# A change to a kernel

A Trainium2 kernel in raw Bass. Each change is traced through the code before it is run; then its result is given, and at the end why.

## The inputs

From the reference program:

~~~python
kernel_name = 'mk_gnn_resnorm_d4_gnn_r16_9bc49c'
~~~

The reference program's inputs, by name, type and shape:

~~~text
x: float32 [3125, 128]
src: int32 [50000]
dst: int32 [50000]
edge_attr_128: float32 [50000, 128]
edge_weight: float32 [50000]
L0_gnn_W1: float32 [128, 128]
L0_gnn_b1: float32 [128]
L0_gnn_W2: float32 [128, 128]
L0_gnn_b2: float32 [128]
L0_gnn_W3: float32 [128, 128]
L0_gnn_b3: float32 [128]
L1_gnn_weight_l: float32 [128, 128]
L1_gnn_weight_r: float32 [128, 128]
L1_gnn_att: float32 [1, 4, 32]
L1_gnn_bias: float32 [128]
L2_gnn_W_f: float32 [384, 128]
L2_gnn_b_f: float32 [128]
L2_gnn_W_s: float32 [384, 128]
L2_gnn_b_s: float32 [128]
L3_gnn_conv_W: float32 [10, 128, 128]
L3_gnn_conv_b: float32 [10, 128]
L3_gnn_ln_g: float32 [10, 128]
L3_gnn_ln_b: float32 [10, 128]
L3_gnn_res_W: float32 [128, 128]
L3_gnn_res_b: float32 [128]
L3_gnn_res_g: float32 [128]
L3_gnn_res_beta: float32 [128]
~~~

## The kernel

This version passes the check below. Parts that the changes do not touch are left out, as marked.

~~~python
import numpy as np
import concourse.bass as bass
from concourse import mybir
F32 = mybir.dt.float32
I32 = mybir.dt.int32
BF16 = mybir.dt.bfloat16
F32R = mybir.dt.float32r
ALU = mybir.AluOpType
ACT = mybir.ActivationFunctionType
AX = mybir.AxisListType
N = 3125
E = 50000
D = 128
# ... lines 14 to 58 left out
def constants(nc, c):
    s_c = c["sems"].take("constants_step")
    with nc.Block() as block:
        @block.gpsimd
# ... lines 63 to 92 left out
def edge_lanes(nc, c, d, x_src, x_dst, x_w, x, columns):
    from contextlib import ExitStack
    with ExitStack() as ctx:
        def sb(name, shape, dt=F32):
            return ctx.enter_context(nc.sbuf_tensor(name, shape, dt))
        def pb(name, shape, dt=F32):
            return ctx.enter_context(nc.psum_tensor(name, shape, dt))
# ... lines 100 to 134 left out
        earlier = c["dinv_b"][:, 2560:2688]
# ... lines 136 to 155 left out
        block = ctx.enter_context(nc.Block())
        @block.sync
# ... lines 158 to 165 left out
        @block.scalar
# ... lines 167 to 178 left out
        @block.gpsimd
# ... lines 180 to 218 left out
        @block.tensor
# ... lines 220 to 251 left out
        @block.vector
        def _(dve):
# ... lines 254 to 266 left out
            o.link(vec.tensor_tensor(node[:, 0, :, :], node[:, 1, :, :], own[:, 0, :].unsqueeze(2).to_broadcast([128, GC, G]), ALU.add))
# ... lines 268 to 314 left out
def build_adjacency(nc, c, d, stage, ly):
    from contextlib import ExitStack
    with ExitStack() as ctx:
        def sb(name, shape, dt=F32):
            return ctx.enter_context(nc.sbuf_tensor(name, shape, dt))
# ... lines 320 to 336 left out
        acc = ctx.enter_context(nc.psum_tensor("adjacency_sum", [128, BANKS, 512], F32))
        xacc = ctx.enter_context(nc.psum_tensor("extra_adjacency_sum", [128, 512], F32))
        xps = ctx.enter_context(nc.psum_tensor("extra_psum", [128, 512], F32))
# ... lines 340 to 351 left out
        block = ctx.enter_context(nc.Block())
# ... lines 353 to 356 left out
        @block.gpsimd
# ... lines 358 to 376 left out
        @block.vector
        def _(dve):
# ... lines 379 to 392 left out
            for n, (b, j, u) in enumerate(units):
# ... lines 394 to 396 left out
                if n not in byact:
                    vec.tensor_tensor(ohr[:, k, 0:m, 0:T], c["ramp"][:, 0:T].unsqueeze(1).to_broadcast([128, m, T]),
                                      tab[:, 0, g0:g0 + m].unsqueeze(2).to_broadcast([128, m, T]), ALU.is_equal)
# ... lines 400 to 428 left out
        @block.tensor
# ... lines 430 to 469 left out
        @block.scalar
# ... lines 471 to 511 left out
        @block.sync
# ... lines 513 to 526 left out
def shared_tensors(nc):
    def sb(name, shape, dt=F32):
        return nc.alloc_sbuf_tensor(name, shape, dt)
    return {
# ... lines 531 to 536 left out
        "att_by_head": sb("att_by_head", [128, HEADS]),
# ... lines 538 to 545 left out
HEADS, HF = 4, 32
SLOPE = 0.2
LOG_EXP = "natural_log_exp_and_others"
def scope(nc, stack):
    def sb(name, shape, dt=F32):
        return stack.enter_context(nc.sbuf_tensor(name, shape, dt))
    def pb(name, shape, dt=F32):
        return stack.enter_context(nc.psum_tensor(name, shape, dt))
# ... lines 554 to 558 left out
PQ = 4
# ... lines 560 to 565 left out
class EdgePath:
# ... lines 567 to 576 left out
        self.after = sb("pairs_up_to_tile", [NS - 1, 1])
# ... lines 578 to 595 left out
    def loads(self, act):
        cut, mid = 128 * 128 * (UTL - 1), 128 * (E // 128)
        act.wait_ge(self.s_pad, 1)
        for row, x, sem in ((self.dst_i, self.x_dst, self.s_ld), (self.src_i, self.x_src, self.s_ls)):
            act.dma_start(row[:, 0:UTL - 1, :], x[0:cut].rearrange("(t p e) -> p t e", p=128, e=128)).then_inc(sem, 16)
            act.dma_start(row[0:FULL, UTL - 1, :], x[cut:mid].rearrange("(p e) -> p e", e=128)).then_inc(sem, 16)
            act.dma_start(row[FULL:FULL + 1, UTL - 1, 0:LAST], x[mid:E].unsqueeze(0)).then_inc(sem, 16)
# ... lines 603 to 611 left out
    def pool(self, pool):
# ... lines 613 to 629 left out
        o.link(g.affine_select(out=by_head[:, :], in_=by_head[:, :], compare_op=ALU.is_ge, fill=0.0, base=0,
                               pattern=[[-HF, HEADS]], channel_multiplier=1))
        o.link(g.affine_select(out=by_head[:, :], in_=by_head[:, :], compare_op=ALU.is_ge, fill=0.0, base=HF - 1,
                               pattern=[[HF, HEADS]], channel_multiplier=-1))
# ... lines 634 to 736 left out
class Layers:
    def __init__(self, nc, c, ctx, tag, weights, vectors, norm, ring=None):
# ... lines 739 to 751 left out
    def take_weights(self):
        self.s_w = self.c["sems"].take(self.tag + "_weights_loaded")
# ... lines 754 to 763 left out
    def load_layer(self, eng, l):
        eng.dma_start(self.w[:, l, :], self.weights[l]).then_inc(self.s_w, 16)
        for r, v in enumerate(self.vectors):
            eng.dma_start(self.rows[r * self.L + l:r * self.L + l + 1, :], v[l].unsqueeze(0)).then_inc(self.s_w, 16)
# ... lines 768 to 862 left out
class NodesNorm:
    def __init__(self, nc, c, ctx, other, out):
# ... lines 865 to 870 left out
        self.spread = sb("out_square_sum", [T, 2, WIDE])
# ... lines 872 to 889 left out
    def scalar(self, act, j):
# ... lines 891 to 898 left out
        self.nc.scalar.activation(self.scale[:, j % 2, 0:k], self.spread[:, j % 2, 0:k], ACT.Ln, bias=self.eps[0:T, 0:1], scale=1.0 / D).then_inc(self.s_ln, 1)
# ... lines 900 to 904 left out
    def vector(self, dve, j):
# ... lines 906 to 912 left out
        vec.scalar_tensor_tensor(rows, self.total[:, j % 2, 0:k].unsqueeze(2).to_broadcast([T, k, D]), -1.0 / D, turned, ALU.mult, ALU.add).then_inc(self.s_c, 1)
# ... lines 914 to 916 left out
        vec.tensor_reduce(self.spread[:, j % 2, 0:k], self.sq[:, 0:k, :], AX.X, ALU.add).then_inc(self.s_v, 1)
        dve.wait_ge(self.s_dv, j + 1)
        vec.tensor_tensor(rows, rows, self.scale[:, j % 2, 0:k].unsqueeze(2).to_broadcast([T, k, D]), ALU.mult).then_inc(self.s_o, 1)
# ... lines 920 to 926 left out
class TablesTail:
    def __init__(self, nc, c, d, ctx, norm, weights, rows, room, path):
# ... lines 929 to 934 left out
        self.s_w, self.s_m, self.s_p, self.s_r, self.s_c = (c["sems"].take("gat_" + n) for n in (
# ... lines 936 to 939 left out
    def load(self, eng):
        for k, w in enumerate(self.weights):
            eng.dma_start(self.w[:, k * D:(k + 1) * D], w).then_inc(self.s_w, 16)
    def tensor(self, pe, j):
        if j == 0:
            pe.wait_ge(self.s_w, 32)
# ... lines 946 to 1040 left out
def gcn_layers(nc, c, d, ly, tail, path=None, branch=None, nodes=None, tables=None, head=None):
# ... lines 1042 to 1044 left out
    with ExitStack() as ctx:
# ... lines 1046 to 1078 left out
        block = ctx.enter_context(nc.Block())
        @block.sync
        def _(sp):
            if tables is not None:
                sp.wait_ge(c["dinv_stored"], 16)
                sp.dma_start(c["dinv_b"][:, :], d["dinv"].unsqueeze(0).to_broadcast([128, N])).then_inc(c["dinv_loaded"], 16)
# ... lines 1085 to 1098 left out
        @block.gpsimd
# ... lines 1100 to 1104 left out
        @block.tensor
        def _(pe):
            if head is None:
                pe.wait_ge(ly.s_w, ly.loads)
# ... lines 1109 to 1190 left out
        @block.scalar
# ... lines 1192 to 1234 left out
        @block.vector
        def _(dve):
# ... lines 1237 to 1240 left out
            if head is None:
                dve.wait_ge(ly.s_w, ly.loads)
# ... lines 1243 to 1245 left out
            if norm:
# ... lines 1247 to 1250 left out
                vec.tensor_tensor(w[:, :, :], w[:, :, :], wm[:, 1, :].unsqueeze(2).to_broadcast([128, L, D]), ALU.subtract).then_inc(s_cs, 1)
# ... lines 1252 to 1256 left out
            def scale(l, b):
# ... lines 1258 to 1260 left out
                vec.tensor_tensor(h[l % 2][:, s0:s0 + k, :], hp[0:T, m % 2, 0:k, :],
                                  c["dinv_n"][:, s0:s0 + k].unsqueeze(2).to_broadcast([T, k, D]), ALU.mult).then_inc(s_hs, 1)
# ... lines 1263 to 1292 left out
                if branch is not None:
                    branch.vector(dve, n)
                if nodes is not None and n > ended:
                    nodes.vector(dve, n - ended - 1)
                if norm:
                    dve.wait_ge(s_dv, n + 1)
                    if n >= 1:
                        dve.wait_ge(s_out, n)
                    vec.scalar_tensor_tensor(yb[:, 0:cols], yk, vecs[:, l:l + 1], sq[:, 0:cols], ALU.add, ALU.mult).then_inc(s_nm, 1)
                if n >= ended:
                    if n == ended and branch is not None:
                        dve.wait_ge(branch.s_x, NSP)
                    dve.wait_ge(s_out, n + 1)
                    if tables is not None:
                        tail.vector(dve, n - ended)
                        tables.vector(dve, n - ended)
                    if nodes is not None:
                        nodes.vector_sum(dve, n - ended)
            if nodes is not None:
                nodes.vector(dve, NSP - 1)
def four(nc, eng, table, b, top):
    return nc.values_load_multi_w_load_instructions(
        table[0:1, b * PQ:(b + 1) * PQ], engines=(eng.engine,), min_val=0, max_val=top,
        skip_runtime_bounds_check_because="a pair's tile is a count of NS - 1 comparisons, its unit the pair's place less that count")[1]
SB = 16
NSB = KP // SB
PER_SB = SB // PQ
BEHIND = PER_SB + 6
BRIDGE_AT = 30
HOLD = BEHIND + 6
def attention(nc, c, d, att, rows, acc, meanwhile):
    from contextlib import ExitStack
    with ExitStack() as ctx:
        sb, pb = scope(nc, ctx)
        HW = HF + 1
        SW = HEADS * HW
        L = PQ * 128
        NL = HEADS * SB
        att_c = sb("att_column", [128, 1])
        att_bd = c["att_by_head"]
        first = sb("superblock_first_node", [T, NSB])
        others = sb("superblock_other_nodes", [T, NSB])
        breaks = sb("lane_breaks", [NL, 3, 4, 128], BF16)
        passes = sb("lane_passes", [1, NSB, 2, HEADS, SB + 1], BF16)
        xj = sb("source_rows", [128, HOLD, PQ, D])
        dr = sb("att_node_rows", [T, 4, L], BF16)
        oht = sb("att_node_onehot_t", [T, 2, L], BF16)
        far = sb("node_distance", [128, PQ, T])
        oh = sb("att_node_onehot", [128, 4, PQ, T])
        low = sb("score_terms_sloped", [128, 2, L])
        u = sb("score_terms", [128, 3, L])
        sc_e = sb("scores", [128, NL])
        up = sb("max_so_far", [NL, 128])
        lane_top = sb("lane_segment_max", [NL, 128])
        ends = sb("lane_end_max", [1, 2, HEADS, SB + 1])
        NE = HEADS * (SB + 1)
        run = sb("max_along_lanes", [1, 2, 2 * NE + 4])
        beside = sb("max_beside_lane_row", [1, 2, NL])
        side = sb("max_beside_lane", [NL, 2])
        half = sb("segment_max_left", [NL, 128])
        top = sb("segment_max", [NL, 128])
        df = sb("score_less_max", [NL, 128])
        wt = sb("weights_by_lane", [NL, 128])
        fall = sb("max_change", [1, HEADS])
        drop = sb("max_change_guarded", [1, HEADS])
        keep = sb("carried_share", [1, HEADS])
        scale = sb("carried_scale", [T, HEADS])
        msg = sb("messages", [128, 2, PQ, HEADS, HW])
        p_z = pb("score_terms_psum", [128, 2, 512])
        p_s = pb("score_psum", [128, 2, 512])
        p_x = pb("lane_psum", [128, 512])
        p_w = pb("weight_psum", [128, 512])
        p_a = pb("pair_sum_psum", [128, 2, 512])
        p_T, p_r, p_c, p_k = p_x[0:NL, 0:128], p_x[0:1, 128:128 + 2 * NL], p_x[0:NL, 384:386], p_x[0:T, 388:388 + HEADS]
        names = ("inputs_loaded", "passes_ready", "att_ready", "first_spread", "first_ready", "sums_cleared", "onehot_t", "distance", "onehot",
                 "terms_sum", "terms_sloped", "terms", "scores", "scores_copied", "scores_turned", "max_so_far", "lane_max", "ends_turned", "ends_copied", "ends_run", "beside",
                 "change", "change_guarded", "side_turned", "side_copied", "left_max", "max", "less_max", "share", "share_spread", "scale",
                 "weights_by_lane", "weights", "weights_copied", "messages", "pair_sums", "rescaled", "node_sums", "halves_added")
        (s_in, s_ps, s_at, s_fs, s_fr, s_cl, s_oht, s_far, s_oh, s_z, s_lo, s_u, s_s, s_sc, s_T, s_up, s_lt, s_r, s_rc, s_rn, s_bd,
         s_fl, s_dp, s_c, s_cc, s_hf, s_tp, s_d, s_k, s_kk, s_sl, s_x, s_w, s_wc, s_msg, s_A, s_rs, s_O, s_hv) = (c["sems"].take("att_" + n) for n in names)
# ... lines 1373 to 1379 stand in the diff
        LATE, AHEAD = NPB + 2 - BEHIND, 2
        def sums(b):
            return p_z if b >= LATE and (b - LATE) % 2 == 0 else p_a
        @block.gpsimd
        def _(pool):
            for b in range(NPB):
                if b >= HOLD:
                    pool.wait_ge(s_msg, b - HOLD + 1)
                for q in range(PQ):
                    pool.indirect_dma_start(xj[:, b % HOLD, q, :], None, d["h_r"],
                                            bass.IndirectOffsetOnAxis(ap=c["pair_src"][:, b * PQ + q:b * PQ + q + 1], axis=0)).then_inc(s_g[b % HOLD], 16)
            for b in range(NPB - HOLD, NPB):
                pool.wait_ge(s_g[b % HOLD], 16 * PQ * (b // HOLD + 1))
            for s0, n in GROUPS:
                pool.wait_ge(s_O, min(NU + s0 + n, KP))
                nc.gpsimd.tensor_tensor(acc[:, 0, s0:s0 + n, :], acc[:, 0, s0:s0 + n, :], acc[:, 1, s0:s0 + n, :], ALU.add).then_inc(s_hv, 1)
            pool.wait_ge(s_hv, len(GROUPS))
        @block.sync
        def _(sp):
            with nc.allow_non_contiguous_dma(reason="one value to a partition"):
                sp.dma_start(att_c[:, :], att.rearrange("o h f -> (h f) o")).then_inc(s_in, 16)
            for b in range(NPB):
                k, s = b % 4, b // PER_SB
                if b == BRIDGE_AT:
                    meanwhile(sp)
                if b % PER_SB == 0:
                    if s >= 3:
                        sp.wait_ge(s_d, s - 2)
                    for h in range(HEADS):
                        sp.dma_start(breaks[h * SB:(h + 1) * SB, s % 3, :, :], d["breaks"][:, s * SB:(s + 1) * SB, :].rearrange("w j e -> j w e")
                                     ).then_inc(s_bk[s % 3], 16)
                if b >= 4:
                    sp.wait_ge(s_oht, b - 3)
                sp.dma_start(dr[:, k, :], d["pair_dst"][b * PQ:(b + 1) * PQ, :].rearrange("k e -> (k e)").unsqueeze(0).to_broadcast([T, L])
                             ).then_inc(s_dr[k], 16)
            for b in range(NPB - 4, NPB):
                sp.wait_ge(s_dr[b % 4], 16 * (b // 4 + 1))
            for s in range(NSB - 3, NSB):
                sp.wait_ge(s_bk[s % 3], 16 * HEADS * (s // 3 + 1))
        @block.tensor
        def _(pe):
            def terms(b):
                tile = four(nc, pe, c["pair_tile"], b, NS - 1)
                pe.wait_ge(s_oht, b + 1)
                pe.wait_ge(s_g[b % HOLD], 16 * PQ * (b // HOLD + 1))
                if b >= 2:
                    pe.wait_ge(s_u, b - 1)
                for q in range(PQ):
                    o = p_z[:, b % 2, q * 128:(q + 1) * 128]
                    nc.tensor.matmul(o, xj[:, b % HOLD, q, :], c["ident"][:, :], start=True, stop=False, is_transpose=True)
                    for p in range(PARTS):
                        m = nc.tensor.matmul(o, rows[:, p, bass.ds(tile[q], 1), :].rearrange("r o f -> r (o f)"), oht[:, b % 2, q * 128:(q + 1) * 128],
                                             start=False, stop=p == PARTS - 1)
                m.then_inc(s_z, 1)
            def scores(b):
                s = b // PER_SB
                pe.wait_ge(s_u, b + 1)
                if s >= 2:
                    pe.wait_ge(s_sc, s - 1)
                for q in range(PQ):
                    j = b % PER_SB * PQ + q
                    m = nc.tensor.matmul(p_s[:, s % 2, j:NL:SB], u[:, b % 3, q * 128:(q + 1) * 128], att_bd[:, :], start=True, stop=True)
                m.then_inc(s_s, 1)
            def turn_scores(s):
                pe.wait_ge(s_sc, s + 1)
                if s >= 1:
                    pe.wait_ge(s_sl, s)
                nc.tensor.transpose(p_T, sc_e[:, :], c["ident"][:, :]).then_inc(s_T, 1)
            def turn_ends(s):
                pe.wait_ge(s_lt, s + 1)
                nc.tensor.matmul(p_r[:, 0:NL], lane_top[:, 127:128], c["ident"][0:NL, 0:NL], start=True, stop=True)
                nc.tensor.matmul(p_r[:, NL:2 * NL], lane_top[:, 0:1], c["ident"][0:NL, 0:NL], start=True, stop=True).then_inc(s_r, 1)
            def turn_sides(s):
                pe.wait_ge(s_bd, s + 1)
                nc.tensor.matmul(p_c[:, 0:1], beside[0:1, 0, :], c["ones"][0:1, 0:1], start=True, stop=True)
                nc.tensor.matmul(p_c[:, 1:2], beside[0:1, 1, :], c["ones"][0:1, 0:1], start=True, stop=True
                                 ).then_inc(s_c, 1)
            def weights(s):
                pe.wait_ge(s_d, s + 1)
                pe.wait_ge(s_k, s + 1)
                nc.tensor.matmul(p_k, c["ones"][0:1, 0:T], keep[:, :], start=True, stop=True).then_inc(s_kk, 1)
# ... lines 1461 to 1469 stand in the diff
                elif b >= 1:
                    pe.wait_ge(s_O, PQ * b)
                for q in range(PQ):
                    m = nc.tensor.matmul(sums(b)[0:T, q // 2, (q % 2) * SW:(q % 2 + 1) * SW], oh[:, b % 4, q, :],
                                         msg[:, b % 2, q, :, :].rearrange("p h f -> p (h f)"), start=True, stop=True)
                m.then_inc(s_A, 1)
            nc.tensor.matmul(p_x[0:T, 0:NSB], c["ones"][0:1, 0:T], c["pair_dst"][0:1, 0:KP:SB], start=True, stop=True).then_inc(s_fs, 1)
            pe.wait_ge(s_at, 1)
            pe.wait_ge(s_fr, 2)
            for i in range(NPB + BEHIND + 1):
                if at(i, 2) is not None:
                    turn_ends(at(i, 2))
                if at(i, 3) is not None:
                    turn_sides(at(i, 3))
                if 2 <= i <= NPB + 1:
                    scores(i - 2)
                if at(i, 4) is not None:
                    weights(at(i, 4))
                if at(i, 1) is not None:
                    turn_scores(at(i, 1))
                if i > BEHIND:
                    scatter(i - BEHIND - 1)
                if i < NPB:
                    terms(i)
        @block.scalar
        def _(act):
            nc.scalar.preload_act_table_set(LOG_EXP)
            def copy_weights(b):
                act.wait_ge(s_w, b // PER_SB + 1)
                if b >= 2:
                    act.wait_ge(s_A, b - 1)
                r = b % PER_SB * PQ
                nc.scalar.copy(msg[:, b % 2, :, :, HF:HW].rearrange("p q h o -> p q (h o)"), p_w[:, 0:NL].rearrange("p (h j) -> p j h", h=HEADS)[:, r:r + PQ, :]
                               ).then_inc(s_wc, 1)
            def onehots(b):
                if b >= 1:
                    act.wait_ge(s_oh, b)
                for q in range(PQ):
                    k = b * PQ + q
                    i = nc.scalar.activation(far[:, q, :], c["ramp"][:, 0:T], ACT.Abs, bias=c["pair_dst"][:, k:k + 1], scale=-1.0)
                i.then_inc(s_far, 1)
                act.wait_ge(s_far, b + 1)
                if b >= 4:
                    act.wait_ge(s_A, b - 3)
                nc.scalar.activation(oh[:, b % 4, :, :], far[:, :, :], ACT.Relu, bias=1.0, scale=-1.0).then_inc(s_oh, 1)
            def sloped(b):
                act.wait_ge(s_z, b + 1)
                if b >= 2:
                    act.wait_ge(s_u, b - 1)
                nc.scalar.activation(low[:, b % 2, :], p_z[:, b % 2, :], ACT.Copy, scale=SLOPE).then_inc(s_lo, 1)
            def copy_scores(s):
                act.wait_ge(s_s, PER_SB * (s + 1))
                if s >= 1:
                    act.wait_ge(s_T, s)
                nc.scalar.copy(sc_e[:, :], p_s[:, s % 2, 0:NL]).then_inc(s_sc, 1)
            def copy_ends(s):
                act.wait_ge(s_r, s + 1)
                if s >= 1:
                    act.wait_ge(s_dp, s)
                    nc.scalar.copy(ends[:, 0, :, 0:1], run[:, (s - 1) % 2, 0:NE].rearrange("o (h j) -> o h j", h=HEADS)[:, :, SB:SB + 1])
                nc.scalar.copy(ends[:, 0, :, 1:SB + 1], p_r[:, 0:NL].rearrange("o (h j) -> o h j", h=HEADS))
                nc.scalar.copy(ends[:, 1, :, 0:SB], p_r[:, NL:2 * NL].rearrange("o (h j) -> o h j", h=HEADS)).then_inc(s_rc, 1)
            def share(s):
                act.wait_ge(s_dp, s + 1)
                if s >= 1:
                    act.wait_ge(s_kk, s)
                nc.scalar.activation(keep[:, :], drop[:, :], ACT.Exp).then_inc(s_k, 1)
            def exponents(s):
                act.wait_ge(s_d, s + 1)
                if s >= 1:
                    act.wait_ge(s_w, s)
                nc.scalar.activation(wt[:, :], df[:, :], ACT.Exp).then_inc(s_x, 1)
            nc.scalar.activation(acc[:, :, :, :].rearrange("r w s f -> r (w s f)"), c["ramp"][0:T, 0:1].to_broadcast([T, 2 * NS * SW]), ACT.Copy, scale=0.0
                                 ).then_inc(s_cl, 1)
            act.wait_ge(s_ps, 1)
            for i in range(NPB + BEHIND):
                if at(i, 4) is not None:
                    exponents(at(i, 4))
                if at(i, 1) is not None:
                    copy_scores(at(i, 1))
                if i >= BEHIND:
                    copy_weights(i - BEHIND)
                if 1 <= i <= NPB:
                    sloped(i - 1)
                if at(i, 2) is not None:
                    copy_ends(at(i, 2))
                if at(i, 3) is not None:
                    share(at(i, 3))
                if 0 <= i - BEHIND + AHEAD < NPB:
                    onehots(i - BEHIND + AHEAD)
            nc.scalar.activation(c["h_t"][:, :], c["ramp"][:, 0:1].to_broadcast([128, N]), ACT.Copy, scale=0.0)
        @block.vector
        def _(dve):
            vec = nc.vector
            vec.memset(passes[:, :, 0, :, 0:1], NEG)
            vec.memset(passes[:, :, 1, :, SB:SB + 1], NEG)
            vec.memset(ends[:, :, :, :], NEG)
            for w, o in ((0, 1), (1, 0)):
                i = vec.tensor_copy(passes[:, :, w, :, o:o + SB], c["lane_passes"][0:1, w, :].rearrange("o (s j) -> o s j", j=SB).unsqueeze(2).to_broadcast([1, NSB, HEADS, SB]))
            i.then_inc(s_ps, 1)
            dve.wait_ge(s_ps, 1)
            dve.wait_ge(s_fs, 1)
            vec.tensor_scalar(first[:, :], p_x[0:T, 0:NSB], c["lane"][0:T, 0:1], None, ALU.is_equal).then_inc(s_fr, 1)
            vec.tensor_scalar(others[:, :], p_x[0:T, 0:NSB], c["lane"][0:T, 0:1], None, ALU.not_equal).then_inc(s_fr, 1)
            dve.wait_ge(s_in, 16)
            vec.tensor_scalar(att_bd[:, :], att_bd[:, :], att_c[:, 0:1], None, ALU.mult).then_inc(s_at, 1)
            dve.wait_ge(s_fr, 2)
            def onehots_t(b):
                dve.wait_ge(s_dr[b % 4], 16 * (b // 4 + 1))
                if b >= 2:
                    dve.wait_ge(s_z, b - 1)
                vec.tensor_scalar(oht[:, b % 2, :], dr[:, b % 4, :], c["lane"][0:T, 0:1], None, ALU.is_equal).then_inc(s_oht, 1)
            def leaky(b):
                dve.wait_ge(s_lo, b + 1)
                if b >= 3:
                    dve.wait_ge(s_s, b - 2)
                vec.tensor_tensor(u[:, b % 3, :], low[:, b % 2, :], p_z[:, b % 2, :], ALU.max).then_inc(s_u, 1)
            def lane_maxima(s):
                dve.wait_ge(s_T, s + 1)
                dve.wait_ge(s_bk[s % 3], 16 * HEADS * (s // 3 + 1))
                if s >= 1:
                    dve.wait_ge(s_d, s)
                vec.tensor_tensor_scan(up[:, :], breaks[:, s % 3, 0, :], p_T, NEG, ALU.add, ALU.max).then_inc(s_up, 1)
                dve.wait_ge(s_up, s + 1)
                vec.tensor_tensor_scan(lane_top[:, ::-1], breaks[:, s % 3, 1, ::-1], up[:, ::-1], NEG, ALU.add, ALU.max).then_inc(s_lt, 1)
            def along_lanes(s):
                k = s % 2
                dve.wait_ge(s_rc, s + 1)
                forth, back = run[:, k, 0:NE], run[:, k, NE + 1:2 * NE + 1]
                def flat(x):
                    return x.rearrange("o h j -> o (h j)")
                vec.tensor_tensor_scan(forth, flat(passes[:, s, 0, :, :]), flat(ends[:, 0, :, :]), NEG, ALU.add, ALU.max).then_inc(s_rn, 1)
                vec.tensor_tensor_scan(back[:, ::-1], flat(passes[:, s, 1, :, :])[:, ::-1], flat(ends[:, 1, :, :])[:, ::-1], NEG, ALU.add, ALU.max
                                       ).then_inc(s_rn, 1)
                dve.wait_ge(s_rn, 2 * (s + 1))
                if s >= 1:
                    dve.wait_ge(s_c, s)
                vec.tensor_copy(beside[:, :, :].rearrange("o w (h j) -> o w h j", h=HEADS),
                                run[:, k, :].rearrange("o (w x) -> o w x", w=2)[:, :, 0:NE].rearrange("o w (h j) -> o w h j", h=HEADS)[:, :, :, 0:SB]).then_inc(s_bd, 1)
                if s >= 1:
                    dve.wait_ge(s_k, s)
                vec.tensor_tensor(fall[:, :], ends[:, 0, :, 0], back.rearrange("o (h j) -> o h j", h=HEADS)[:, :, 0], ALU.subtract).then_inc(s_fl, 1)
                dve.wait_ge(s_fl, s + 1)
                vec.tensor_scalar(drop[:, :], fall[:, :], 0.0, None, ALU.min).then_inc(s_dp, 1)
            def maxima(s):
                dve.wait_ge(s_c, s + 1)
                vec.tensor_copy(side[:, :], p_c).then_inc(s_cc, 1)
                dve.wait_ge(s_cc, s + 1)
                vec.scalar_tensor_tensor(half[:, :], breaks[:, s % 3, 2, :], side[:, 0:1], lane_top[:, :], ALU.add, ALU.max).then_inc(s_hf, 1)
                dve.wait_ge(s_hf, s + 1)
                vec.scalar_tensor_tensor(top[:, :], breaks[:, s % 3, 3, :], side[:, 1:2], half[:, :], ALU.add, ALU.max).then_inc(s_tp, 1)
                dve.wait_ge(s_tp, s + 1)
                if s >= 1:
                    dve.wait_ge(s_x, s)
                vec.tensor_tensor(df[:, :], p_T, top[:, :], ALU.subtract).then_inc(s_d, 1)
            def carried(s):
                dve.wait_ge(s_kk, s + 1)
                if s >= 2:
# ... lines 1628 to 1636 stand in the diff
                dve.wait_ge(s_A, b + 1)
                carries = b % PER_SB == 0 and b
                if carries:
                    dve.wait_ge(s_sl, s + 1)
                    dve.wait_ge(s_O, PQ * b)
                    for w in range(2):
                        heads = acc[:, w, bass.ds(tile[0], 1), :].rearrange("r o (h f) -> r (o h) f", h=HEADS)
                        vec.tensor_tensor(heads, heads, scale[:, :].unsqueeze(2).to_broadcast([T, HEADS, HW]), ALU.mult).then_inc(s_rs, 1)
                for q in range(PQ):
                    k = b * PQ + q
                    dve.wait_ge(s_O, k - 1) if k >= 2 else dve.wait_ge(s_cl, 1)
                    if carries and q < 2:
                        dve.wait_ge(s_rs, 2 * s)
                    o = acc[:, q % 2, bass.ds(tile[q], 1), :].rearrange("r o f -> r (o f)")
                    vec.tensor_tensor(o, o, sums(b)[0:T, q // 2, (q % 2) * SW:(q % 2 + 1) * SW], ALU.add).then_inc(s_O, 1)
            onehots_t(0)
            for i in range(NPB + BEHIND + 1):
                if BEHIND <= i < NPB + BEHIND:
                    message(i - BEHIND)
                if 1 <= i <= NPB:
                    leaky(i - 1)
                if at(i, 2) is not None:
                    along_lanes(at(i, 2))
                if at(i, 3) is not None:
                    maxima(at(i, 3))
                if i + 1 < NPB:
                    onehots_t(i + 1)
                if at(i, 4) is not None:
                    carried(at(i, 4))
                if at(i, 1) is not None:
                    lane_maxima(at(i, 1))
                if i > BEHIND:
                    merge(i - BEHIND - 1)
class Bridge:
    def __init__(self, nc, c, ctx):
        sb, _ = scope(nc, ctx)
        self.w = sb("gate_node_weights", [128, 2, 2 * D])
        self.bias = sb("gate_bias", [T, 2 * D])
        self.att_bias = sb("attention_bias", [128, 1])
        self.s_w, self.s_n = (c["sems"].take("bridge_" + n) for n in ("weights_loaded", "weights_negated"))
    def load(self, eng, nc, w_f, w_s, b_f, b_s, att_bias):
        for t in range(2):
            eng.dma_start(self.w[:, t, 0:D], w_f[t * D:(t + 1) * D, :]).then_inc(self.s_w, 16)
            eng.dma_start(self.w[:, t, D:2 * D], w_s[t * D:(t + 1) * D, :]).then_inc(self.s_w, 16)
        eng.dma_start(self.bias[:, 0:D], b_f.unsqueeze(0).to_broadcast([T, D])).then_inc(self.s_w, 16)
        eng.dma_start(self.bias[:, D:2 * D], b_s.unsqueeze(0).to_broadcast([T, D])).then_inc(self.s_w, 16)
        with nc.allow_non_contiguous_dma(reason="one value to a partition"):
            eng.dma_start(self.att_bias[:, :], att_bias.unsqueeze(1)).then_inc(self.s_w, 16)
    LOADS = 16 * 7
GROUPS = [(s, min(4, NS - s)) for s in range(0, NS, 4)]
def bridge_and_gate(nc, c, d, br, acc, rows, ea, w_f, w_s, ly, room):
    from contextlib import ExitStack
    with ExitStack() as ctx:
        sb, pb = scope(nc, ctx)
        HW, W, NG_ = HF + 1, 2 * D, len(GROUPS)
        near, wide = room
        out = near[0:T, 0:2 * 4 * W].rearrange("r (k s f) -> r k s f", k=2, s=4)
        y = near[0:T, 8 * W:8 * W + 8 * D].rearrange("r (k s f) -> r k s f", k=2, s=4)
        t = near[:, 8 * W + 8 * D:8 * W + 8 * D + 2 * CW].rearrange("f (k c) -> f k c", k=2)
        we = sb("edge_weights", [128, W])
        xj = near[:, 0:4 * PQ * W].rearrange("p (k q f) -> p k q f", k=4, q=PQ)
        e_n = sb("edge_features", [128, 4, PQ, D])
        e_t = sb("edge_features_t", [128, 2, PQ * 128])
        dr = sb("gate_node_rows", [T, 4, PQ * 128], BF16)
        oh = sb("gate_node_onehot", [128, 4, PQ, T])
        oht = sb("gate_node_onehot_t", [T, 2, PQ * 128], BF16)
        z = wide[:, N:N + 2 * PQ * W].rearrange("p (k q f) -> p k q f", k=2, q=PQ)
        ab = sb("gate_core_abs", [128, PQ, W])
        sp_ = sb("gate_core_softplus", [128, PQ, W])
        msg = sb("gate_messages", [128, 2, PQ, D])
        odd = wide[:, 0:N]
        den = sb("weight_sum", [T, 2, 4, HEADS])
        inv = sb("weight_sum_inverse", [T, 2, 4, HEADS])
        sq = sb("norm1_squares", [128, 2, CW])
        eps = sb("norm1_eps", [128, 1])
        full = sb("gate_target_full", [T, 3, 4, W])
        banks = pb("gate_banks", [128, 8, 512])
        CORES = 3
        p_t = banks[:, 0, :].rearrange("f (k r) -> f k r", k=4)
        p_v = banks[:, 1, :]
# ... lines 1717 to 1734 left out
        (s_w, s_wn, s_cl, s_oh, s_oht, s_eT, s_et, s_z, s_zr, s_ab, s_ex, s_ln, s_sp, s_gt, s_msg, s_A, s_O, s_fin) = (
# ... lines 1736 to 1739 left out
        block = ctx.enter_context(nc.Block())
# ... lines 1741 to 1746 left out
        @block.gpsimd
# ... lines 1748 to 1760 left out
        @block.sync
        def _(sp):
            def edges(b):
# ... lines 1764 to 1766 left out
                sp.dma_start(dr[:, k, :], d["pair_dst"][b * PQ:(b + 1) * PQ, :].rearrange("k e -> (k e)").unsqueeze(0).to_broadcast([T, PQ * 128])
# ... lines 1768 to 1773 left out
            sp.dma_start(we[:, 0:D], w_f[2 * D:3 * D, :]).then_inc(s_w, 16)
            sp.dma_start(we[:, D:W], w_s[2 * D:3 * D, :]).then_inc(s_w, 16)
# ... lines 1776 to 1783 left out
            sp.wait_ge(ly.s_w, ly.loads)
# ... lines 1785 to 1787 left out
        @block.tensor
        def _(pe):
# ... lines 1790 to 1834 left out
            def core(b):
# ... lines 1836 to 1842 left out
                if b >= CORES:
                    pe.wait_ge(s_msg, b - CORES + 1)
# ... lines 1845 to 1851 left out
            def scatter(b):
                pe.wait_ge(s_msg, b + 1)
                if b >= 1:
                    pe.wait_ge(s_O, PQ * b)
                for q in range(PQ):
                    m = nc.tensor.matmul(p_a[:, q * T:(q + 1) * T], msg[:, b % 2, q, :], oh[:, b % 4, q, :], start=True, stop=True)
                m.then_inc(s_A, 1)
# ... lines 1859 to 1884 left out
        @block.scalar
# ... lines 1886 to 1944 left out
        @block.vector
        def _(dve):
            vec = nc.vector
            vec.memset(eps[:, :], EPS).then_inc(s_e, 1)
            def normed(g):
                s0, n = GROUPS[g]
                a = acc[:, 0, s0:s0 + n, :].rearrange("r s (h f) -> r s h f", h=HEADS)
                vec.tensor_scalar(den[:, g % 2, 0:n, :], a[:, :, :, HF:HW].rearrange("r s h o -> r s (h o)"), 1e-16, None, ALU.max).then_inc(s_sg, 1)
# ... lines 1953 to 1957 left out
                vec.tensor_tensor(y[:, g % 2, 0:n, :].rearrange("r s (h f) -> r (s h) f", h=HEADS), a[:, :, :, 0:HF].rearrange("r s h f -> r (s h) f"),
                                  inv[:, g % 2, 0:n, :].rearrange("r s h -> r (s h)").unsqueeze(2).to_broadcast([T, n * HEADS, HF]), ALU.mult).then_inc(s_y, 1)
# ... lines 1960 to 1970 left out
            def biased(g):
# ... lines 1972 to 1975 left out
                vec.tensor_tensor(stage[g % 4][:, 0:n, :], p_src[g % 2][:, 0:n, :], br.bias[:, :].unsqueeze(1).to_broadcast([T, n, W]), ALU.add).then_inc(s_sc, 1)
# ... lines 1977 to 1986 left out
            def onehots(b):
# ... lines 1988 to 1991 left out
                if b >= 4:
                    dve.wait_ge(s_A, b - 3)
                vec.tensor_tensor(oh[:, b % 4, :, :], c["ramp"][:, 0:T].unsqueeze(1).to_broadcast([128, PQ, T]),
                                  c["pair_dst"][:, b * PQ:(b + 1) * PQ].unsqueeze(2).to_broadcast([128, PQ, T]), ALU.is_equal).then_inc(s_oh, 1)
# ... lines 1996 to 2001 left out
            def softplus(b):
                dve.wait_ge(s_ln, b + 1)
                if b >= 1:
                    dve.wait_ge(s_msg, b)
                vec.scalar_tensor_tensor(sp_[:, :, :], z[:, b % 2, :, :], 0.0, core_of(b), ALU.max, ALU.add).then_inc(s_sp, 1)
            def message(b):
                dve.wait_ge(s_gt, b + 1)
                dve.wait_ge(s_oh, b + 1)
                if b >= 2:
                    dve.wait_ge(s_A, b - 1)
                vec.tensor_tensor(msg[:, b % 2, :, :], gate_of(b), sp_[:, :, D:W], ALU.mult).then_inc(s_msg, 1)
            def merge(b):
                node = four(nc, dve, c["pair_node"], b, N - T)
                dve.wait_ge(s_A, b + 1)
# ... lines 2016 to 2028 left out
            for i in range(NG_ + 3):
# ... lines 2030 to 2033 left out
                if i == 0:
                    dve.wait_ge(br.s_w, br.LOADS)
# ... lines 2036 to 2043 left out
                if i == 3:
                    dve.wait_ge(s_w, 32)
# ... lines 2046 to 2068 left out
def graph_network(nc, a, out):
# ... lines 2070 to 2081 left out
    near = middle.enter_context(nc.sbuf_tensor("near_room", [128, PARTS * NS * D // 2], F32))
# ... lines 2083 to 2106 left out
    with middle:
        sb, _ = scope(nc, middle)
        wide = sb("wide_room", [128, 2 * NS * HEADS * (HF + 1)])
# ... lines 2110 to 2143 left out
~~~

## The check

Each version is built for the chip and then run in the instruction-level simulator with its race detector on. The run must end, and the outputs must be finite and agree with the reference within bounds. A version can fail by a data race, a semaphore race, a deadlock, NaN or inf, wrong values, a read of memory that it has not written, or a refusal by the build. The simulator fills memory that was never written with NaN and refuses most reads of bytes that still belong to an earlier tile. The race detector takes semaphore waits and drains, with what follows from them, as order. Queue order serves between TensorE's matmuls and transposes, except in the row-tile case below; on another engine it does not order a compute instruction's write after an earlier compute instruction's read, whatever the distance. It also counts as data races, when nothing orders them, two engines on one PSUM bank and 32-partition quadrant, reads included; two matmuls from different row tiles of one tiling mode into one bank and quadrant; and two Pool instructions in which different Q7 cores both read or both write the same 16 partitions, the cores being counted from each operand's start partition. A wait on an engine's compute instruction covers its earlier compute instructions. Most reads of SBUF or PSUM bytes last written under another tensor's name are refused, padding included.

## Change 1, to the kernel above

~~~diff
--- before.py
+++ after.py
@@ -1373,7 +1373,7 @@
         s_g = [c["sems"].take(f"att_sources_gathered_{k}") for k in range(HOLD)]
         s_dr = [c["sems"].take(f"att_node_rows_loaded_{k}") for k in range(4)]
         s_bk = [c["sems"].take(f"att_breaks_loaded_{k}") for k in range(3)]
-        block = ctx.enter_context(nc.Block())
+        block = ctx.enter_context(nc.Block(no_gpsimd_drain=True))
         def at(i, t):
             s, r = divmod(i - PER_SB - 1 - t, PER_SB)
             return s if r == 0 and 0 <= s < NSB else None
@@ -1461,9 +1461,11 @@
                 pe.wait_ge(s_x, s + 1)
                 if s >= 1:
                     pe.wait_ge(s_wc, PER_SB * s)
+                    pe.wait_ge(s_msg, PER_SB * s)
                 nc.tensor.transpose(p_w[:, 0:NL], wt[:, :], c["ident"][0:NL, 0:NL]).then_inc(s_w, 1)
             def scatter(b):
                 pe.wait_ge(s_msg, b + 1)
+                pe.wait_ge(s_wc, b + 1)
                 pe.wait_ge(s_oh, b + 1)
                 if b >= LATE:
                     pe.wait_ge(s_O, PQ * (b - 1))
@@ -1628,9 +1630,13 @@
                     dve.wait_ge(s_rs, 2 * (s - 1))
                 vec.scalar_tensor_tensor(scale[:, :], p_k, first[:, s:s + 1], others[:, s:s + 1].to_broadcast([T, HEADS]), ALU.mult, ALU.add).then_inc(s_sl, 1)
             def message(b):
-                dve.wait_ge(s_wc, b + 1)
+                dve.wait_ge(s_w, b // PER_SB + 1)
+                if b >= 2:
+                    dve.wait_ge(s_A, b - 1)
+                r = b % PER_SB * PQ
+                spread = p_w[:, 0:NL].rearrange("p (h j) -> p j h", h=HEADS)[:, r:r + PQ, :]
                 vec.tensor_tensor(msg[:, b % 2, :, :, 0:HF], xj[:, b % HOLD, :, :].rearrange("p q (h f) -> p q h f", h=HEADS),
-                                  msg[:, b % 2, :, :, HF:HW].to_broadcast([128, PQ, HEADS, HF]), ALU.mult).then_inc(s_msg, 1)
+                                  spread.unsqueeze(3).to_broadcast([128, PQ, HEADS, HF]), ALU.mult).then_inc(s_msg, 1)
             def merge(b):
                 tile = four(nc, dve, c["pair_tile"], b, NS - 1)
                 s = b // PER_SB
~~~

### Trace

**Step 1. The hunks in diff order.**
- Hunk 1: the attention block becomes `nc.Block(no_gpsimd_drain=True)`, which touches the end of the block on Pool.
- Hunk 2: PE's `weights(s)` adds `pe.wait_ge(s_msg, PER_SB * s)` before the transpose into `p_w`, and `scatter(b)` adds `pe.wait_ge(s_wc, b + 1)`.
- Hunk 3: DVE's `message(b)` drops its wait on `s_wc`. It waits on `s_w` at `b // PER_SB + 1` and on `s_A` at `b - 1`, and reads `p_w` (PSUM) instead of `msg[..., HF:HW]`.

Constants: SB = 16, PQ = 4, PER_SB = 4, BEHIND = 10, HOLD = 16, NL = 64.

**Step 2. Can Pool work outlive the block without the drain?**
The last gathers are waited for by `pool.wait_ge(s_g[b % HOLD], ...)`, and the last adds by `pool.wait_ge(s_hv, len(GROUPS))`. Each of those adds increments `s_hv`. All visible Pool work in this block is therefore awaited on Pool before it ends. How the builder ends a block without the drain is not printed, so nothing rests on it.

**Step 3. Is the new operand legal?**
`spread` is `p_w[:, 0:64]` seen as (p, j, h), cut to `[128, 4, 4]`, with `unsqueeze(3)` broadcast to `[128, 4, 4, 32]`. The strides are 1 for q, 16 for h and 0 for f. The first input, `xj`, is in SBUF, so only one tensor input comes from PSUM, which the Trainium skill's PSUM page allows for VectorE. For b = 5, r = 4 and the columns are 4..7 of each head, the same ones `copy_weights(5)` takes. Values agree.

**Step 4. Are `xj` and the `msg` slot ready for DVE?**
Before message(b), DVE has run leaky(b), which waits on `s_lo` from `sloped(b)`. That waits on `s_z`, whose matmuls follow `pe.wait_ge(s_g[...])`. The gather is therefore complete. For the slot, message(2) needs scatter(0) finished: `s_A >= 1` gives that. DVE writes columns 0:32 and ACT column 32, which are different bytes.

**Step 5. Does scatter get both halves?**
Formerly `s_msg >= b + 1` implied the ACT copy. That implication is gone, and the added `s_wc >= b + 1` replaces it. scatter(0) waits on `s_msg >= 1` and `s_wc >= 1`, so both halves are written.

**Step 6. Is `p_w` overwritten too early, or does a cycle form?**
weights(1) waits on `s_wc >= 4` and `s_msg >= 4`, so both readers of superblock 0 are done. message(3) runs at i = 13 on DVE and needs `s_w >= 1` and `s_A >= 2`, with scatter(1) issued at i = 12 on PE. `at(i, 4)` for s = 1 is i = 4 + 5 + 4 = 13, where PE's `weights(1)` stands before `scatter(2)`. message(3) needs only scatter(1), already issued, so the wait is met. The existing `s_wc >= 4` wait has the same demand through copy_weights(3). No cycle appears here.

**Step 7. Do ACT and DVE now meet in the `p_w` bank?**
`p_w` is `[128, 512]` F32, a 2 KiB row, one full bank over all four quadrants. `copy_weights(b)` reads it on ACT after `s_w >= b // 4 + 1` and, from b = 2, `s_A >= b - 1`. `message(b)` reads it on DVE after exactly those conditions.

At b = 0 both wait only for `s_w >= 1`, the transpose of weights(0). Is there an indirect order? ACT would precede DVE if message(0) waited on something after copy_weights(0). The DVE waits before it, up to i = 9, include leaky(8), needing `s_lo >= 9`; `sloped(8)` is at ACT i = 9, ahead of copy_weights(0) at i = 10. The next, leaky(9), needs `s_lo >= 10`, but comes after message(0). So this order is absent. DVE would precede ACT if ACT waited on something after message(0). `copy_weights(0)` stands after `exponents` and `copy_scores` at that trip, and its own wait is on `s_w`, raised by a transpose that depends on `s_x`, earlier than message(0). So neither order exists.

**Step 8. Does a later trip differ?**
At b = 5, both need `s_w >= 2` and `s_A >= 4`. scatter(3) orders both after messages and copies 0..3, but not against one another at b = 5. The last b is alike. The removed `dve.wait_ge(s_wc, b + 1)` was the line keeping DVE behind the ACT read. The skill's PSUM page says that two engines reading one bank and quadrant collide, reads included, with ScalarE-read against VectorE-read named.

**Step 9. Weighing.**
Operands, values, slot reuse and waits hold. The fault is the unordered ACT read and DVE read of the `p_w` bank, starting at b = 0 on the same `s_w` increment. The check counts that as a data race, and no printed line closes it. The forecast is a data race through a PSUM bank conflict between `copy_weights` and `message`.

Verdict before the run: it fails with a data race (chance of passing: 4 in 100).

### Result

The version failed with a data race.

~~~text
PsumBankConflict: PSUM bank conflict (core 0): Activation READ(weight_psum) and the earlier DVE READ(weight_psum) both use PSUM bank 5, partitions 0-31, and nothing orders them: the earlier instruction is DVE instruction #879 and engine Activation is only synchronized with DVE instructions through #874.
Prior Instruction I-21716 : DVE TensorTensor wait:S[att_weights]>=1 out=[dt.float32@messages_set:[[1056, 128], [33, 16], [1, 32]]] in=[dt.float32@source_rows_set:[[8192, 128], [1, 512]], dt.float32@weight_psum_set:[[512, 128], [1, 4], [16, 4], [0, 32]]] op=AluOpType.mult  update:S[att_messages]++1
Current Instruction I-19867 : ACT TensorCopy wait:S[att_weights]>=1 out=[dt.float32@messages_set+32:[[1056, 128], [33, 16]]] in=[dt.float32@weight_psum_set:[[512, 128], [1, 4], [16, 4]]]  update:S[att_weights_copied]++1
~~~

## Trying a fix

Step 7 found this: DVE #879, message(0), and the Activation copy_weights(0) read weight_psum's bank 5 after the same att_weights>=1; Activation knows DVE only through #874. Order is needed both ways: message(b) after copy_weights(b), and copy_weights(b + 1) after message(b).

~~~diff
--- before.py
+++ after.py
@@ -1499,4 +1499,6 @@
             def copy_weights(b):
                 act.wait_ge(s_w, b // PER_SB + 1)
+                if b >= 1:
+                    act.wait_ge(s_msg, b)
                 if b >= 2:
                     act.wait_ge(s_A, b - 1)
@@ -1632,4 +1634,5 @@
             def message(b):
                 dve.wait_ge(s_w, b // PER_SB + 1)
+                dve.wait_ge(s_wc, b + 1)
                 if b >= 2:
                     dve.wait_ge(s_A, b - 1)
~~~

The reads of the bank become one chain: copy_weights(0), message(0), copy_weights(1), and so on; `weights(s)` already waits for both readers. The new risk is a deadlock. ACT at trip i needs the message of DVE's trip i - 1, and DVE needs a copy that precedes `sloped(i - 1)`, so no cycle closes. What remains is a hidden fault after the block, where the omitted Pool drain matters. Chance of passing: 90 in 100.

The patched version passed the check.

The pass confirms that the two waits close the race and that no deadlock or hidden fault shows; the patched version was not run on a chip. The patch cures the fault and keeps the direct PSUM read. It gives up any overlap of the two reads and the change's freeing of `message` from the copy. By the printed waits the reverse order would also close the race: `message(b)` waiting for `s_wc >= b`, `copy_weights(b)` for `s_msg >= b + 1`; that was not run.

## Why change 1 failed

The deciding rule, in the check and in the Trainium skill's PSUM page, is that two engines may not touch one bank and quadrant unordered, reads included. Before the change DVE read the copied column of `msg` in SBUF, so of these two engines only ACT read the bank. On a chip colliding readers mostly get wrong data, less of it for smaller footprints, so harm is possible where the reads overlap.

The trace in hindsight. The trace's forecast was right, and for the right cause; step 7 decided it.

One detail in step 7 is false: copy_weights(0) "stands after `exponents` and `copy_scores` at that trip". At `i = 10`, `at(10, 4)` is None; exponents(0) ran at `i = 9`, and only copy_scores(1) precedes the copy. The conclusion is unaffected.

The trace left neighbouring b untested: copy b against message b - 1 was also unordered at some b, first at `b = 1`, which the patched version's `s_msg` wait covers. At `b = 4` it was ordered, since `weights(1)` waits for `s_msg >= 4`.

With `s_wc >= b + 1` back in `message`, its waits on `s_w` and `s_A` are implied by those of the copy, and the `s_wc` wait in `scatter` is implied by `s_msg`. They are redundant but harmless.

Step 2 left the builder's block end open; the patched version keeps `no_gpsimd_drain=True` and passes, so no fault of it shows in the simulator, but how the builder ends the block is not printed.

To carry over. When a change lets a second engine read or write a PSUM bank and quadrant that another engine uses, check that waits or drains, with what follows from them, order every two accesses of the two engines there, reads included: those of one trip against each other, and those of neighbouring trips.
